# A change to a kernel

A Trainium2 kernel in raw Bass. Each change is traced through the code before it is run; then its result is given, and at the end why.

## The inputs

The reference program's inputs, by name, type and shape:

~~~text
L0_attn_x: float32 [16, 512, 256]
L0_attn_Wq: float32 [512, 256]
L0_attn_Wkv_down: float32 [64, 256]
L0_attn_Wk_up: float32 [512, 64]
L0_attn_Wv_up: float32 [512, 64]
L0_attn_Wo: float32 [256, 512]
L0_ffn_w_gate: float32 [704, 256]
L0_ffn_w_up: float32 [704, 256]
L0_ffn_w_down: float32 [256, 704]
~~~

## The kernel

This version passes the check below. Parts that the changes do not touch are left out, as marked.

~~~python
from contextlib import ExitStack
import concourse.bass as bass
from concourse import mybir
ALU = mybir.AluOpType
ACT = mybir.ActivationFunctionType
AX = mybir.AxisListType
F32 = mybir.dt.float32
F32R = mybir.dt.float32r
U32 = mybir.dt.uint32
BF16 = mybir.dt.bfloat16
P = 128
BLOCK = 16
EXPONENT = 0x7F800000
MAGIC = 1.5 * 2.0 ** 22
MAGIC_SQUARE = (2.0 ** 22 / 6) ** 0.5
MAGIC_LEAST = 2.0 ** 24 / 3
# ... lines 17 to 21 left out
class At:
    def __init__(self, c, k=0, i=None):
        self.c, self.k, self.i = c, k, i
    def plus(self, d):
        return At(self.c + d, self.k, self.i)
    def over(self, n):
        return At(self.c // n, self.k // n, self.i)
    def times(self, n, d=0):
        return At(self.c * n + d, self.k * n, self.i)
    def value(self):
        return self.c if self.i is None else self.i * self.k + self.c
    def n(self, per=1, add=0):
        return self.times(per, add).value()
    def any(self, per=1, add=0):
        return self.i is not None or self.c * per + add > 0
    def within(self, n):
        return self.i is not None or 0 <= self.c < n
def transformer_layer(nc, x, Wq, Wkv_down, Wk_up, Wv_up, Wo, w_gate, w_up, w_down, out):
    B, T, D = x.shape
    R = Wkv_down.shape[0]
    HD = Wq.shape[0]
    DH = 64
    H = HD // DH
    I = w_gate.shape[0]
    PAIRS = H // 2
    QH = 4
    CH = T // P
    KD = D // P
    HALF = I // 2
    IB = [(a, min(P, HALF - a)) for a in range(0, HALF, P)]
    NB = len(IB)
    SLOTS = B * H
    assert R == DH == 64 and H == 2 * CH and T == 512 and KD == 2 and HALF % BLOCK == 0 and NB == 3
    assert B % 2 == 0 and B >= 6
    with ExitStack() as ctx:
        def sb(name, shape, dt=F32):
            return ctx.enter_context(nc.sbuf_tensor(name, shape, dt))
        def sem(name):
            return ctx.enter_context(nc.semaphore(name))
        x_in = sb("x_in", [P, 2, CH, D])
        acc = sb("acc", [P, 2, CH, D])
        xn = sb("xn", [P, 2, D])
        xq = sb("xq", [P, 2, D])
        xt_hi = sb("xt_hi", [P, 2, 2 * KD, T], F32R)
        xt_lo = sb("xt_lo", [P, 2, 2 * KD, T], F32R)
        lat = sb("lat", [P, 2, T], F32R)
        lat1 = sb("lat1", [R + 1, 2, T], F32R)
# ... lines 69 to 74 stand in the diff
        on_hi = sb("on_hi", [P, PAIRS, T], F32R)
        wq_in = sb("wq_in", [P, CH, D])
        on = sb("on", [P, T])
        inv_b = sb("inv_b", [P, T])
        key_sum = sb("key_sum", [P, 2, T])
# ... lines 80 to 87 stand in the diff
        h_magic = sb("h_magic", [P, HALF], BF16)
        x_magic = sb("x_magic", [P, D], BF16)
        NBH, NBX = HALF // BLOCK, D // BLOCK
        h_small = sb("h_small", [P, 2, 4, NBH])
        x_small = sb("x_small", [P, 2, 4, NBX])
        wgu_hi = sb("wgu_hi", [P, KD, 2 * I], F32R)
        wgu_lo = sb("wgu_lo", [P, KD, 2 * I], F32R)
        wd_hi = sb("wd_hi", [P, 2, NB, D], F32R)
        wd_lo = sb("wd_lo", [P, 2, NB, D], F32R)
# ... lines 97 to 102 left out
        ident = sb("ident", [P, P])
        row_max = sb("row_max", [P, 2, CH])
        neg_max = sb("neg_max", [CH, 2, P], F32R)
# ... lines 106 to 131 left out
        m0, m1, m2 = psum("m0"), psum("m1"), psum("m2")
# ... lines 133 to 144 left out
        wq_done = sem("wq_done")
        w_psum = sem("w_psum")
# ... lines 147 to 149 left out
        x_norm_done = sem("x_norm_done")
        x_square = sem("x_square")
        x_magic_done = sem("x_magic_done")
        x_round = sem("x_round")
# ... lines 154 to 157 left out
        xn_done = sem("xn_done")
        xt_psum = sem("xt_psum")
        xt_hi_done = sem("xt_hi_done")
        xt_lo_done = sem("xt_lo_done")
        lat_psum = sem("lat_psum")
        lat_hi_done = sem("lat_hi_done")
        lat_lo_done = sem("lat_lo_done")
        ltok_psum = sem("ltok_psum")
        ltok_part = sem("ltok_part")
        ltok_done = sem("ltok_done")
# ... lines 168 to 173 stand in the diff
        neg_done = sem("neg_done")
        neg_placed = [sem(f"neg_placed{b}") for b in range(2)]
        st_psum = sem("st_psum")
        exp_done = sem("exp_done")
        pv_done = sem("pv_done")
        sum_step = sem("sum_step")
        den_psum = sem("den_psum")
        inv_done = sem("inv_done")
# ... lines 182 to 189 left out
        silu_done = sem("silu_done")
        hid_done = sem("hid_done")
        h_scales = sem("h_scales")
        h_norm_done = sem("h_norm_done")
        h_square = sem("h_square")
        h_magic_done = sem("h_magic_done")
        h_round = sem("h_round")
        h_grid = sem("h_grid")
        hq_done = sem("hq_done")
        ht_psum = sem("ht_psum")
        ht_hi_done = sem("ht_hi_done")
# ... lines 201 to 206 stand in the diff
        def next_chunk(t):
            n = t.plus(11).over(2)
            return n if t.c % 2 and n.within(B * CH) else None
        def norm_chunk(t):
            return next_chunk(t.plus(1))
        def q_pair(t):
            m = t.plus(3).over(2)
            return m if t.c % 2 and m.within(B * PAIRS) else None
# ... lines 215 to 217 left out
        def ltok_seq(t):
            s = t.over(H).plus(1)
            return s if t.c % H == 6 and s.within(B) else None
        def weighed_pair(t):
            m = t.plus(-2).over(2)
            return m if t.c % 2 == 0 and m.within(B * PAIRS) else None
        def scaled_pair(t):
            m = t.plus(-3).over(2)
# ... lines 226 to 247 stand in the diff
        def early_jobs():
            yield ("lat", None, P, KD * P, wl_hi[:, :, :].rearrange("p k c -> p (k c)"),
                   wl_lo[:, :, :].rearrange("p k c -> p (k c)"), 1.0)
            for k in range(KD):
                yield ("qk", k, P, H * R, wqk_hi[:, k, :], wqk_lo[:, k, :], DH ** -0.5)
# ... lines 253 to 271 left out
        EARLY = list(early_jobs())
        JOBS = EARLY + list(late_jobs())
        WBANKS = [st[0], st[1], po, m0]
        LOWS = [sum(job[5] is not None for job in JOBS[:n]) for n in range(len(JOBS) + 1)]
        def lead_work(t):
            i = t.c + len(LEAD)
            quants = (min(2 * i, len(WQUANT)), min(2 * i + 2, len(WQUANT)))
            last = [0] * 7 + [len(EARLY)] + [len(EARLY) + 8] * 2 + [len(JOBS)] * 2
            return range(*quants), range(last[i - 1] if i else 0, last[i])
        WQUANT = []
        for w in (gate_w, up_w):
            WQUANT += [(w[:, n, :], min(P, I - n * P), D) for n in range(NR)]
        for n in range(KD):
            WQUANT += [(down_w[:, n, j * HALF:(j + 1) * HALF], P, HALF) for j in range(2)]
        block = ctx.enter_context(nc.Block())
        @block.sync
        def _(sp):
# ... lines 289 to 296 stand in the diff
            for n, (dst, src) in enumerate(((gate_w, w_gate), (up_w, w_up))):
                sp.dma_start(dst[:, 0:I // P, :], src[0:full, :].rearrange("(n p) d -> p n d", p=P)).then_inc(f_loaded[n], 16)
                sp.dma_start(dst[0:I - full, I // P, :], src[full:I, :]).then_inc(f_loaded[n], 16)
            for c in range(1, CH):
                load_x(At(0), c)
            sp.dma_start(wq_w, Wq.rearrange("(n p) d -> p n d", p=P)).then_inc(w_loaded, 16)
            sp.dma_start(wo_w, Wo.rearrange("(n p) e -> p n e", p=P)).then_inc(w_loaded, 16)
            for u in range(2):
                sp.dma_start(latw[u * R:(u + 1) * R, :], Wkv_down).then_inc(w_loaded, 16)
            sp.wait_ge(zeroed, 1)
# ... lines 307 to 310 left out
            sp.dma_start(down_w, w_down.rearrange("(n p) i -> p n i", p=P)).then_inc(f_loaded[2], 16)
            def slot(t):
                m = weighed_pair(t)
                if m is not None:
                    sp.wait_ge(inv_done, m.n(1, 1))
                    sp.dma_start(inv_rows[m.c % 2].rearrange("v (p j) -> (v p) j", p=R), inv_den[:, m.c % 2, :]).then_inc(inv_stored, 16)
                u = t.plus(1)
                if u.within(SLOTS):
                    sp.wait_ge(neg_done, u.n(1, 1))
                    sp.dma_start(q_lo[R:R + 1, u.c % QH, :].bitcast(F32), neg_max[:, u.c % 2, :].bitcast(F32)).then_inc(neg_placed[u.c % 2], 16)
                if m is not None:
                    sp.wait_ge(inv_stored, m.n(16, 16))
                    for v in range(2):
                        sp.dma_start(inv_b[v * R:(v + 1) * R, :],
                                     inv_rows[m.c % 2, v:v + 1, :].broadcast_to([R, T])).then_inc(inv_spread, 16)
                m = wov_half(t.plus(-1))
                if m is not None:
                    s, j = m.over(2), m.c % 2
                    if t.i is None:
# ... lines 330 to 338 stand in the diff
                for j in range(2):
                    sp.wait_ge(out_stored[b][j], 16 * B // 2)
        @block.gpsimd
        def _(pool):
            pool.memset(pflat[:, NR * D + KD * I:NR * D + KD * I + 2 * PAIRS * P], 0.0).then_inc(zeroed, 1)
            pool.memset(ident[:, :], 0.0).then_inc(const_ready, 1)
# ... lines 345 to 354 left out
            def weight_norm(q):
                w, rows, cols = WQUANT[q]
                if q >= 2:
                    pool.wait_ge(wq_done, q - 1)
# ... lines 359 to 372 left out
            def add_keys(t, kc):
                total, last = key_sum[:, t.c % 2, :], probs[:, t.c % 2, kc, :]
# ... lines 375 to 383 left out
            def slot(t):
                w = t.plus(-1)
                if w.within(SLOTS):
                    add_keys(w, 3)
                m = split_pair(t)
                if m is not None:
                    pool.wait_ge(on_hi_done, m.n(1, 1))
                    pool.tensor_tensor(on_lo[:, m.c % PAIRS, :], on[:, :], on_hi[:, m.c % PAIRS, :].bitcast(F32),
                                       ALU.subtract).then_inc(on_lo_done, 1)
                if w.within(SLOTS):
                    pool.wait_ge(h_round, w.n(1, 1))
                    if w.any(1, -1):
                        pool.wait_ge(ht_psum, w.n(1, -1))
                    pool.tensor_tensor(h_norm[:, :], h_norm[:, :], h_magic[:, :], ALU.subtract).then_inc(h_grid, 1)
                    pool.wait_ge(h_grid, w.n(1, 1))
                    times_blocks(hq[:, w.c % 2, 0:HALF], h_norm[:, :], h_small[:, w.c % 2, 1, :]).then_inc(hq_done, 1)
                n = norm_chunk(w)
                if n is not None:
                    pool.wait_ge(x_round, n.n(1, 1))
                    if n.any(1, -1):
                        pool.wait_ge(xt_psum, n.n(1, -1))
                    pool.tensor_tensor(x_norm[:, :], x_norm[:, :], x_magic[:, :], ALU.subtract).then_inc(x_grid, 1)
                    pool.wait_ge(x_grid, n.n(1, 1))
                    times_blocks(xq[:, n.c % 2, :], x_norm[:, :], x_small[:, n.c % 2, 1, :]).then_inc(xq_done, 1)
                n = norm_chunk(t)
                if n is not None:
                    pool.wait_ge(stats_step, n.n(4, 4))
                    pool.tensor_tensor(rstd[:, n.c % 2, 1:2], rstd[:, n.c % 2, 0:1], minus_half[:, :],
                                       ALU.pow).then_inc(rstd_step, 1)
                if t.i is None and t.c < 0:
                    weights(t, 0)
                if t.within(SLOTS):
                    if t.any():
                        pool.wait_ge(hq_done, t.n())
                    pool.wait_ge(h_scales, t.n(SCALE_STEPS, SCALE_STEPS))
                    times_blocks(h_norm[:, :], hid[:, t.c % 2, :], h_small[:, t.c % 2, 3, :]).then_inc(h_norm_done, 1)
                if n is not None:
                    if n.any():
                        pool.wait_ge(xq_done, n.n())
                    pool.wait_ge(x_scales, n.n(SCALE_STEPS, SCALE_STEPS))
                    times_blocks(x_norm[:, :], xn[:, n.c % 2, :], x_small[:, n.c % 2, 3, :]).then_inc(x_norm_done, 1)
                if t.i is None and t.c < 0:
                    weights(t, 1)
                if t.within(SLOTS):
                    add_keys(t, 1)
                    add_keys(t, 2)
# ... lines 430 to 432 left out
        def _(act):
            def jobs(numbers):
                for n in numbers:
                    _, _, rows, cols, hi, _, factor = JOBS[n]
                    act.wait_ge(w_psum, n + 1)
                    act.activation(hi, WBANKS[n % 4][0:rows, 0:cols], ACT.Copy, scale=factor).then_inc(w_hi_done, 1)
            def weights(t, half):
                for q in lead_work(t)[0][half:half + 1]:
# ... lines 441 to 443 left out
                    act.activation(square, w_set(q)[0:rows, 0:cols], ACT.Square, scale=MAGIC_SQUARE).then_inc(w_square, 1)
# ... lines 445 to 447 left out
                    act.activation(w_magic[0:rows, q % 2, 0:cols], square, ACT.Copy, bias=MAGIC_LEAST).then_inc(w_magic_done, 1)
            def slot(t):
                def exp(kc):
                    if t.within(SLOTS):
                        act.wait_ge(st_psum, t.n(CH, kc + 1))
                        if t.over(2).any(CH, kc + 1 - CH):
                            act.wait_ge(pv_done, t.over(2).n(CH, kc + 1 - CH))
# ... lines 455 to 460 stand in the diff
                    if m.over(PAIRS).any(2):
                        act.wait_ge(wov_psum, m.over(PAIRS).n(2))
                    act.activation(on_hi[:, m.c % PAIRS, :], on[:, :], ACT.Copy).then_inc(on_hi_done, 1)
                if t.within(SLOTS):
                    act.wait_ge(gate_psum, t.n(1, 1))
                    if t.any(1, -1):
                        act.wait_ge(h_norm_done, t.n(1, -1))
                    act.activation(hid[:, t.c % 2, :], m0[:, 0:HALF], ACT.Tanh, scale=0.5).then_inc(tanh_done, 1)
                u = t.plus(1)
                if u.within(SLOTS):
# ... lines 471 to 491 stand in the diff
                    act.activation(lat[:, s.c % 2, :], m1[:, :], ACT.Copy).then_inc(lat_hi_done, 1)
                    act.activation(lat1[0:R, s.c % 2, :], m1[0:R, :], ACT.Copy).then_inc(lat_hi_done, 1)
# ... lines 494 to 511 stand in the diff
                    act.wait_ge(xt_psum, n.n(1, 1))
                    act.activation(xt_hi[:, b, :, c * P:(c + 1) * P], m2[:, :].rearrange("p (k q) -> p k q", k=2 * KD),
                                   ACT.Copy).then_inc(xt_hi_done, 1)
# ... lines 515 to 521 stand in the diff
                jobs(lead_work(t)[1])
                slot(t)
                weights(t, 1)
            all_slots(act, slot)
        @block.vector
        def _(dve):
# ... lines 528 to 537 left out
            def to_grid(a, e, step, done):
# ... lines 539 to 542 left out
                dve.tensor_tensor(a, a, e, ALU.add).then_inc(step, 1)
            def jobs(numbers):
                for n in numbers:
                    _, _, rows, cols, hi, lo, factor = JOBS[n]
                    if lo is not None:
                        dve.wait_ge(w_hi_done, n + 1)
                        dve.scalar_tensor_tensor(lo, WBANKS[n % 4][0:rows, 0:cols], factor, hi.bitcast(F32),
                                                 ALU.mult, ALU.subtract).then_inc(w_lo_done, 1)
# ... lines 551 to 562 left out
            def weights(t, half):
                for q in lead_work(t)[0][half:half + 1]:
# ... lines 565 to 569 left out
                    dve.tensor_tensor(ratio, ratio, w_magic[0:rows, q % 2, 0:cols], ALU.add).then_inc(w_round, 1)
            def slot(t):
                m = weighed_pair(t)
                if m is not None:
# ... lines 574 to 576 left out
                    dve.reciprocal(inv_den[:, m.c % 2, :], m2[:, 0:T // R]).then_inc(inv_done, 1)
                n = norm_chunk(t)
                if n is not None:
                    s, c, b = n.over(CH), n.c % CH, n.c % 2
                    chunk = x_in[:, s.c % 2, c, :]
                    dve.wait_ge(x_loaded[s.c % 2][c], s.over(2).n(16, 16))
# ... lines 583 to 587 left out
                    dve.tensor_tensor(rstd[:, b, 0:1], mean_var[:, b, 1:2], rstd[:, b, 0:1], ALU.add).then_inc(stats_step, 1)
                if t.i is None and t.c < 0:
                    weights(t, 0)
                if t.within(SLOTS):
                    h = hid[:, t.c % 2, :]
                    dve.wait_ge(tanh_done, t.n(1, 1))
# ... lines 594 to 604 stand in the diff
                    dve.tensor_tensor(h, h, m1[:, 0:HALF], ALU.mult).then_inc(hid_done, 1)
                if t.within(SLOTS):
                    dve.wait_ge(hid_done, t.n(1, 1))
                    if t.any(1, -1):
                        dve.wait_ge(hq_done, t.n(1, -1))
                    scales(h, h_small[:, t.c % 2, :, :], h_scales, t)
                m = scaled_pair(t)
                if m is not None:
                    dve.wait_ge(inv_spread, m.n(32, 32))
                    dve.wait_ge(pv_done, m.n(CH, CH))
                    if m.any():
                        dve.wait_ge(on_hi_done, m.n())
                        dve.wait_ge(on_lo_done, m.n())
# ... lines 618 to 635 stand in the diff
                        dve.wait_ge(xt_psum, n.n(1, -1))
                    dve.tensor_scalar(xn[:, b, :], chunk, mean_var[:, b, 0:1], rstd[:, b, 1:2],
                                      ALU.subtract, ALU.mult).then_inc(xn_done, 1)
                    dve.wait_ge(xn_done, n.n(1, 1))
                    if n.any(1, -1):
                        dve.wait_ge(xq_done, n.n(1, -1))
                    scales(xn[:, b, :], x_small[:, b, :, :], x_scales, n)
                s = lat_seq(t)
                if s is not None:
                    dve.wait_ge(lat_hi_done, s.n(2, 1))
                    low = lat[R:P, s.c % 2, :]
# ... lines 647 to 657 stand in the diff
                if m is not None:
# ... lines 659 to 665 stand in the diff
                    c, v = m.c % CH, m.over(CH).c % 2
                    dve.wait_ge(xt_hi_done, m.n(1, 1))
                    dve.tensor_tensor(xt_lo[:, v, :, c * P:(c + 1) * P], m2[:, :].rearrange("p (k q) -> p k q", k=2 * KD),
                                      xt_hi[:, v, :, c * P:(c + 1) * P].bitcast(F32), ALU.subtract).then_inc(xt_lo_done, 1)
                s = ltok_seq(t)
# ... lines 671 to 686 stand in the diff
            dve.memset(wd_hi[:, :, NB - 1, :].bitcast(F32), 0.0).then_inc(ones_ready, 1)
            dve.memset(wd_lo[:, :, NB - 1, :].bitcast(F32), 0.0).then_inc(ones_ready, 1)
            for t in LEAD:
                js = lead_work(t)[1]
                jobs(js)
                slot(t)
            all_slots(dve, slot)
        @block.tensor
        def _(pe):
            def limbs(dst, terms):
                ms = [m for lh, ll, rh, rl in terms for m in ((lh, rh), (lh, rl), (ll, rh))]
                for n, (a, b) in enumerate(ms):
                    last = pe.matmul(dst, a, b, start=(n == 0), stop=(n == len(ms) - 1))
                return last
# ... lines 701 to 707 left out
            def jobs(numbers):
                for n in numbers:
# ... lines 710 to 714 left out
                    if n in QUANTS:
                        pe.wait_ge(wq_done, QUANTS[n])
# ... lines 717 to 719 left out
                    if kind == "gu":
                        w, k, a, rows = index
                        for r in range(0, rows, P):
                            m = min(P, rows - r)
                            last = pe.transpose(bank[:, r:r + m], w[0:m, a + r // P, k * P:(k + 1) * P], ident[0:m, 0:m])
                    elif kind == "down":
                        a, w = index
                        for k in range(KD):
                            last = pe.transpose(bank[0:w, k * P:(k + 1) * P], down_w[:, k, a:a + w], ident[:, :])
                    elif kind == "lat":
                        for k in range(KD):
                            last = pe.transpose(bank[:, k * P:(k + 1) * P], latw[:, k * P:(k + 1) * P], ident[:, :])
                    elif kind == "qk":
                        for m in range(PAIRS):
                            last = pe.matmul(bank[:, m * P:(m + 1) * P], wq_w[:, m, index * P:(index + 1) * P],
                                             wk_bd[:, m, :], start=True, stop=True)
                    elif kind == "wo_t":
                        for m in range(2):
                            for k in range(KD):
                                last = pe.transpose(bank[:, m * D + k * P:m * D + (k + 1) * P],
                                                    wo_w[:, k, (index + m) * P:(index + m + 1) * P], ident[:, :])
                    else:
                        pe.wait_ge(w_hi_done, n - 1)
                        for m in range(2):
# ... lines 744 to 802 stand in the diff
                    keys = slice(kc * P, (kc + 1) * P)
                    pe.matmul(st[kc % 2][:, :], lat[:, s.c % 2, keys], q_hi[:, h, :], start=True, stop=False)
                    pe.matmul(st[kc % 2][:, :], lat1[:, s.c % 2, keys], q_lo[:, h, :], start=False, stop=True).then_inc(st_psum, 1)
            def weigh(t):
                m = weighed_pair(t)
                if m is not None:
# ... lines 809 to 811 left out
                    pe.wait_ge(ltok_done, s.n(1, 1))
                    for kc in range(CH):
                        pe.wait_ge(exp_done, m.n(2 * CH, CH + kc + 1))
                        for v in range(2):
                            last = pe.matmul(po[v * R:(v + 1) * R, :], lat_tok[:, s.c % 2, kc, 0:R], probs[:, v, kc, :],
                                             start=(kc == 0), stop=(kc == CH - 1))
                        last.then_inc(pv_done, 1)
                    m2_free(t.plus(-1))
                    pe.wait_ge(sum_step, m.n(2 * (CH - 1), 2 * (CH - 1)))
                    for j in range(T // R):
                        for v in range(2):
                            last = pe.matmul(m2[v * R:(v + 1) * R, j:j + 1],
                                             key_sum[:, v, :].rearrange("p (q j) -> p q j", j=T // R)[:, :, j],
                                             lat_tok[:, s.c % 2, 0, R:R + 1], start=True, stop=True)
                    last.then_inc(den_psum, 1)
            def slot(t):
                weigh(t)
# ... lines 829 to 873 stand in the diff
                        m1_free(t.plus(-1))
                        m1_free(t.plus(-2))
                if s is not None:
                    b = s.c % 2
# ... lines 878 to 883 stand in the diff
                    limbs(m1[:, :], [(wqk_hi[:, k, cols], wqk_lo[:, k, cols], xt_hi[:, b, k, :], xt_lo[:, b, k, :])
# ... lines 885 to 896 stand in the diff
                    for c in range(2):
                        tok = slice((2 * (m.c % 2) + c) * P, (2 * (m.c % 2) + c + 1) * P)
                        last = limbs(m0[:, c * D:(c + 1) * D], [(on_hi[:, p, tok], on_lo[:, p, tok], wov_hi[:, p, :], wov_lo[:, p, :])
# ... lines 900 to 912 stand in the diff
                if n is not None:
                    pe.wait_ge(xn_done, n.n(1, 1))
                    pe.wait_ge(xq_done, n.n(1, 1))
                    for v, src in enumerate((xn, xq)):
                        for k in range(KD):
# ... lines 918 to 928 stand in the diff
                if t.c == -4:
                    pe.wait_ge(ones_ready, 5)
                slot(t)
            pe.wait_ge(w_hi_done, len(JOBS))
            pe.wait_ge(w_lo_done, LOWS[-1])
            all_slots(pe, slot)
# ... lines 935 to 951 left out
~~~

## The check

Each version is built for the chip and then run in the instruction-level simulator with its race detector on. The run must end, and the outputs must be finite and agree with the reference within bounds. A version can fail by a data race, a semaphore race, a deadlock, NaN or inf, wrong values, a read of memory that it has not written, or a refusal by the build. The simulator fills memory that was never written with NaN and refuses most reads of bytes that still belong to an earlier tile.

## Change 1, to the kernel above

~~~diff
--- before.py
+++ after.py
@@ -69,6 +69,8 @@
         lat_tok = sb("lat_tok", [P, 2, CH, R + 2])
         q_hi = sb("q_hi", [P, QH, T], F32R)
         q_lo = sb("q_lo", [R + 1, QH, T], F32R)
+        qp_hi = sb("qp_hi", [P, T], F32R)
+        qp_lo = sb("qp_lo", [P, T], F32R)
         with nc.sbuf_tensor("weights_in", [P, 3 * CH * T], F32) as stage:
             pflat = stage[:, :]
         probs = sb("probs", [P, 2, CH, T])
@@ -80,8 +82,8 @@
         on_lo = sb("on_lo", [P, PAIRS, T], F32R)
         hid = sb("hid", [P, 2, HALF])
         hq = sb("hq", [P, 2, NB * P])
-        ht_hi = sb("ht_hi", [P, 2, NB, P], F32R)
-        ht_lo = sb("ht_lo", [P, 2, NB, P], F32R)
+        ht_hi = sb("ht_hi", [P, 4, NB, P], F32R)
+        ht_lo = sb("ht_lo", [P, 4, NB, P], F32R)
         h_norm = sb("h_norm", [P, HALF])
         x_norm = sb("x_norm", [P, D])
         w_magic = sb("w_magic", [P, 2, HALF], BF16)
@@ -168,6 +170,7 @@
         q_psum = sem("q_psum")
         q_hi_done = sem("q_hi_done")
         q_lo_done = sem("q_lo_done")
+        q_placed = [sem(f"q_placed{b}") for b in range(2)]
         mx_psum = sem("mx_psum")
         mx_taken = sem("mx_taken")
         mt_psum = sem("mt_psum")
@@ -201,6 +204,7 @@
         ht_lo_done = sem("ht_lo_done")
         down_psum = sem("down_psum")
         down_taken = sem("down_taken")
+        res_loaded = [sem(f"res_loaded{c}") for c in range(CH)]
         wov_psum = sem("wov_psum")
         out_done = sem("out_done")
         out_stored = [[sem(f"out_stored{b}{j}") for j in range(2)] for b in range(2)]
@@ -226,22 +230,20 @@
             return m if t.c % 2 and m.within(B * PAIRS) else None
         def split_pair(t):
             return weighed_pair(t.plus(-2))
+        def down_chunk(t):
+            n = t.plus(-5).over(2)
+            return n if t.c % 2 and n.within(B * CH) else None
         def wov_half(t):
             s = t.over(H).plus(-1)
             m = s.times(2, t.c % H - 2)
             return m if t.c % H in (2, 3) and m.within(B * 2) else None
         LEAD = [At(c) for c in range(-12, 0)]
-        TAIL = [At(SLOTS + c) for c in range(5)]
+        TAIL = [At(SLOTS + c) for c in range(6)]
         def lead_slots(slot):
             for t in LEAD:
                 slot(t)
         def all_slots(eng, slot):
-            for c in range(2 * H):
-                slot(At(c))
-            with eng.Fori(1, B // 2 - 1) as i:
-                for c in range(2 * H):
-                    slot(At(c, 2 * H, i))
-            for c in range(SLOTS - 2 * H, SLOTS):
+            for c in range(SLOTS):
                 slot(At(c))
             for t in TAIL:
                 slot(t)
@@ -289,8 +291,8 @@
             def load_x(s, c):
                 if s.i is None and s.c == 1 and c == 0:
                     sp.wait_ge(w_psum, len(EARLY))
-                if s.i is None and s.c >= 2:
-                    sp.wait_ge(down_taken, s.plus(-2).n(H, 2 * c + 1))
+                if s.c >= 2:
+                    sp.wait_ge(xn_done, s.plus(-2).n(CH, c + 1))
                 sp.dma_start(x_in[:, s.c % 2, c, :], x[s.value(), c * P:(c + 1) * P, :]).then_inc(x_loaded[s.c % 2][c], 16)
             load_x(At(0), 0)
             full = (I // P) * P
@@ -330,9 +332,29 @@
                         sp.wait_ge(out_done, m.n(1, 1))
                     sp.dma_start(out[s.value(), j * 2 * P:(j + 1) * 2 * P, :].rearrange("(c p) d -> p c d", p=P),
                                  acc[:, s.c % 2, 2 * j:2 * j + 2, :]).then_inc(out_stored[s.c % 2][j], 16)
-                s = t.plus(-3).over(H).plus(2)
-                if t.c % 2 and s.plus(-1).within(B - 1):
-                    load_x(s, (t.c - 3) % H // 2)
+                m = q_pair(t)
+                if m is not None:
+                    place = q_placed[m.c % 2]
+                    sp.wait_ge(q_hi_done, m.n(1, 1))
+                    for u in range(2):
+                        for v in range(2):
+                            sp.dma_start(q_hi[v * R:(v + 1) * R, 2 * m.c % QH + u, :].bitcast(F32),
+                                         qp_hi[u * R:(u + 1) * R, :].bitcast(F32)).then_inc(place, 16)
+                    sp.wait_ge(q_lo_done, m.n(1, 1))
+                    for u in range(2):
+                        sp.dma_start(q_lo[0:R, 2 * m.c % QH + u, :].bitcast(F32), qp_lo[u * R:(u + 1) * R, :].bitcast(F32)).then_inc(place, 16)
+                d = t.over(2)
+                if t.c % 2 == 0 and d.within(B * CH):
+                    s, c = d.over(CH), d.c % CH
+                    if d.c == 0:
+                        sp.wait_ge(w_psum, len(JOBS))
+                        sp.wait_ge(wq_done, len(WQUANT))
+                    if s.c >= 2:
+                        sp.wait_ge(out_stored[s.c % 2][c // 2], s.over(2).n(16))
+                    sp.dma_start(acc[:, s.c % 2, c, :], x[s.value(), c * P:(c + 1) * P, :]).then_inc(res_loaded[c], 16)
+                n = t.plus(17).over(2)
+                if t.c % 2 and 2 * CH <= n.c < B * CH:
+                    load_x(n.over(CH), n.c % CH)
             lead_slots(slot)
             all_slots(sp, slot)
             for b in range(2):
@@ -455,6 +477,18 @@
                         if kc == 0 and t.any(CH - 1, 1 - CH):
                             act.wait_ge(sum_step, t.n(CH - 1, 1 - CH))
                         act.activation(probs[:, t.c % 2, kc, :], st[kc % 2][:, :], ACT.Exp).then_inc(exp_done, 1)
+                w = t.plus(-1)
+                if w.within(SLOTS):
+                    act.wait_ge(h_norm_done, w.n(1, 1))
+                    act.activation(hid[:, w.c % 2, :], h_norm[:, :], ACT.Square, scale=MAGIC_SQUARE).then_inc(h_square, 1)
+                    act.wait_ge(h_square, w.n(1, 1))
+                    act.activation(h_magic[:, :], hid[:, w.c % 2, :], ACT.Copy, bias=MAGIC_LEAST).then_inc(h_magic_done, 1)
+                n = norm_chunk(w)
+                if n is not None:
+                    act.wait_ge(x_norm_done, n.n(1, 1))
+                    act.activation(xq[:, n.c % 2, :], x_norm[:, :], ACT.Square, scale=MAGIC_SQUARE).then_inc(x_square, 1)
+                    act.wait_ge(x_square, n.n(1, 1))
+                    act.activation(x_magic[:, :], xq[:, n.c % 2, :], ACT.Copy, bias=MAGIC_LEAST).then_inc(x_magic_done, 1)
                 m = split_pair(t)
                 if m is not None:
                     act.wait_ge(on_done, m.n(1, 1))
@@ -471,21 +505,16 @@
                     act.wait_ge(mt_psum, u.n(1, 1))
                     if u.over(2).any(16):
                         act.wait_ge(neg_placed[u.c % 2], u.over(2).n(16))
-                    act.activation(neg_max[:, u.c % 2, :], m2[0:CH, 0:P], ACT.Copy, scale=-1.0).then_inc(neg_done, 1)
+                    act.activation(neg_max[:, u.c % 2, :], m2[0:CH, NB * P:(NB + 1) * P], ACT.Copy, scale=-1.0).then_inc(neg_done, 1)
                 u = t.plus(-2)
                 if u.within(SLOTS):
                     act.wait_ge(ht_psum, u.n(1, 1))
-                    act.activation(ht_hi[:, u.c % 2, :, :], m2[:, 0:NB * P].rearrange("p (k q) -> p k q", k=NB),
+                    act.activation(ht_hi[:, u.c % 4, :, :], m2[:, 0:NB * P].rearrange("p (k q) -> p k q", k=NB),
                                    ACT.Copy).then_inc(ht_hi_done, 1)
                 exp(0)
                 exp(1)
                 exp(2)
                 exp(3)
-                if t.within(SLOTS):
-                    act.wait_ge(h_norm_done, t.n(1, 1))
-                    act.activation(hid[:, t.c % 2, :], h_norm[:, :], ACT.Square, scale=MAGIC_SQUARE).then_inc(h_square, 1)
-                    act.wait_ge(h_square, t.n(1, 1))
-                    act.activation(h_magic[:, :], hid[:, t.c % 2, :], ACT.Copy, bias=MAGIC_LEAST).then_inc(h_magic_done, 1)
                 s = lat_seq(t)
                 if s is not None:
                     act.wait_ge(lat_psum, s.n(1, 1))
@@ -494,18 +523,9 @@
                 m = q_pair(t)
                 if m is not None:
                     act.wait_ge(q_psum, m.n(1, 1))
-                    if m.any(2 * CH, -2 * CH):
-                        act.wait_ge(st_psum, m.n(2 * CH, -2 * CH))
-                    for u in range(2):
-                        for v in range(2):
-                            act.activation(q_hi[v * R:(v + 1) * R, 2 * m.c % QH + u, :], m1[u * R:(u + 1) * R, :],
-                                           ACT.Copy).then_inc(q_hi_done, 1)
-                n = norm_chunk(t)
-                if n is not None:
-                    act.wait_ge(x_norm_done, n.n(1, 1))
-                    act.activation(xq[:, n.c % 2, :], x_norm[:, :], ACT.Square, scale=MAGIC_SQUARE).then_inc(x_square, 1)
-                    act.wait_ge(x_square, n.n(1, 1))
-                    act.activation(x_magic[:, :], xq[:, n.c % 2, :], ACT.Copy, bias=MAGIC_LEAST).then_inc(x_magic_done, 1)
+                    if m.any(1, -1):
+                        act.wait_ge(q_placed[m.plus(-1).c % 2], m.plus(-1).over(2).n(6 * 16, 6 * 16))
+                    act.activation(qp_hi[:, :], m1[:, :], ACT.Copy).then_inc(q_hi_done, 1)
                 n = next_chunk(t)
                 if n is not None:
                     c, b = n.c % CH, n.over(CH).c % 2
@@ -515,7 +535,7 @@
                 s = ltok_seq(t)
                 if s is not None:
                     act.wait_ge(ltok_psum, s.n(1, 1))
-                    act.activation(lat_tok[:, s.c % 2, :, 0:R], m2[:, :].rearrange("p (c r) -> p c r", c=CH)[:, :, 0:R],
+                    act.activation(lat_tok[:, s.c % 2, :, 0:R], m1[:, :].rearrange("p (c r) -> p c r", c=CH)[:, :, 0:R],
                                    ACT.Copy).then_inc(ltok_part, 1)
             for t in LEAD:
                 weights(t, 0)
@@ -594,11 +614,21 @@
                     dve.scalar_tensor_tensor(h, h, 1.0, m0[:, 0:HALF], ALU.add, ALU.mult).then_inc(silu_done, 1)
                 max_rows(t, 0)
                 max_rows(t, 1)
+                w = t.plus(-1)
+                r = norm_chunk(w)
+                if w.within(SLOTS):
+                    dve.wait_ge(h_norm_done, w.n(1, 1))
+                    dve.wait_ge(h_magic_done, w.n(1, 1))
+                    dve.tensor_tensor(h_norm[:, :], h_norm[:, :], h_magic[:, :], ALU.add).then_inc(h_round, 1)
+                if r is not None:
+                    dve.wait_ge(x_norm_done, r.n(1, 1))
+                    dve.wait_ge(x_magic_done, r.n(1, 1))
+                    dve.tensor_tensor(x_norm[:, :], x_norm[:, :], x_magic[:, :], ALU.add).then_inc(x_round, 1)
                 u = t.plus(-2)
                 if u.within(SLOTS):
                     dve.wait_ge(ht_hi_done, u.n(1, 1))
-                    dve.tensor_tensor(ht_lo[:, u.c % 2, :, :], m2[:, 0:NB * P].rearrange("p (k q) -> p k q", k=NB),
-                                      ht_hi[:, u.c % 2, :, :].bitcast(F32), ALU.subtract).then_inc(ht_lo_done, 1)
+                    dve.tensor_tensor(ht_lo[:, u.c % 4, :, :], m2[:, 0:NB * P].rearrange("p (k q) -> p k q", k=NB),
+                                      ht_hi[:, u.c % 4, :, :].bitcast(F32), ALU.subtract).then_inc(ht_lo_done, 1)
                 if t.within(SLOTS):
                     dve.wait_ge(up_psum, t.n(1, 1))
                     dve.wait_ge(silu_done, t.n(1, 1))
@@ -618,18 +648,12 @@
                     dve.tensor_tensor(on[:, :], po[:, :], inv_b[:, :], ALU.mult).then_inc(on_done, 1)
                 max_rows(t, 2)
                 max_rows(t, 3)
-                if u.within(SLOTS):
-                    s, c, j = u.over(H), u.c % H // 2, u.c % 2
-                    a = acc[:, s.c % 2, c, :]
-                    dve.wait_ge(down_psum, u.n(1, 1))
-                    if j:
-                        dve.wait_ge(down_taken, u.n())
-                        before = a
-                    else:
-                        if s.over(2).any(16):
-                            dve.wait_ge(out_stored[s.c % 2][c // 2], s.over(2).n(16))
-                        before = x_in[:, s.c % 2, c, :]
-                    dve.tensor_tensor(a, m0[:, 0:D], before, ALU.add).then_inc(down_taken, 1)
+                d = down_chunk(t)
+                if d is not None:
+                    a = acc[:, d.over(CH).c % 2, d.c % CH, :]
+                    dve.wait_ge(res_loaded[d.c % CH], d.over(CH).n(16, 16))
+                    dve.wait_ge(down_psum, d.n(1, 1))
+                    dve.tensor_tensor(a, m0[:, 0:D], a, ALU.add).then_inc(down_taken, 1)
                 if n is not None:
                     dve.wait_ge(rstd_step, n.n(1, 1))
                     if n.any(1, -1):
@@ -647,11 +671,8 @@
                     dve.tensor_tensor(low, m1[R:P, :], low.bitcast(F32), ALU.subtract).then_inc(lat_lo_done, 1)
                 m = q_pair(t)
                 if m is not None:
-                    for v in range(2):
-                        h = 2 * m.c % QH + v
-                        dve.wait_ge(q_hi_done, m.n(4, 2 * v + 2))
-                        dve.tensor_tensor(q_lo[0:R, h, :], m1[v * R:(v + 1) * R, :], q_hi[v * R:(v + 1) * R, h, :].bitcast(F32),
-                                          ALU.subtract).then_inc(q_lo_done, 1)
+                    dve.wait_ge(q_hi_done, m.n(1, 1))
+                    dve.tensor_tensor(qp_lo[:, :], m1[:, :], qp_hi[:, :].bitcast(F32), ALU.subtract).then_inc(q_lo_done, 1)
                 if t.i is None and t.c < 0:
                     weights(t, 1)
                 m = wov_half(t)
@@ -659,7 +680,7 @@
                     s, j = m.over(2), m.c % 2
                     a = acc[:, s.c % 2, 2 * j:2 * j + 2, :].rearrange("p c d -> p (c d)")
                     dve.wait_ge(wov_psum, m.n(1, 1))
-                    dve.wait_ge(down_taken, s.n(H, H))
+                    dve.wait_ge(down_taken, m.n(2, 2))
                     dve.tensor_tensor(a, m0[:, :], a, ALU.add).then_inc(out_done, 1)
                 m = next_chunk(t)
                 if m is not None:
@@ -671,16 +692,8 @@
                 if s is not None:
                     whole = lat_tok[:, s.c % 2, :, 0:R]
                     dve.wait_ge(ltok_part, s.n(1, 1))
-                    dve.tensor_tensor(whole, m2[:, :].rearrange("p (c r) -> p c r", c=CH)[:, :, R:P], whole,
+                    dve.tensor_tensor(whole, m1[:, :].rearrange("p (c r) -> p c r", c=CH)[:, :, R:P], whole,
                                       ALU.add).then_inc(ltok_done, 1)
-                if t.within(SLOTS):
-                    dve.wait_ge(h_norm_done, t.n(1, 1))
-                    dve.wait_ge(h_magic_done, t.n(1, 1))
-                    dve.tensor_tensor(h_norm[:, :], h_norm[:, :], h_magic[:, :], ALU.add).then_inc(h_round, 1)
-                if n is not None:
-                    dve.wait_ge(x_norm_done, n.n(1, 1))
-                    dve.wait_ge(x_magic_done, n.n(1, 1))
-                    dve.tensor_tensor(x_norm[:, :], x_norm[:, :], x_magic[:, :], ALU.add).then_inc(x_round, 1)
             dve.memset(lat1[R:R + 1, :, :].bitcast(F32), 1.0).then_inc(ones_ready, 1)
             dve.memset(hq[:, :, HALF:NB * P], 0.0).then_inc(ones_ready, 1)
             dve.memset(lat_tok[:, :, :, R:R + 2], 1.0).then_inc(ones_ready, 1)
@@ -744,59 +757,64 @@
                             last = pe.matmul(bank[:, m * D:(m + 1) * D], wv_bd[:, index + m, :], wo_t[:, index + m, :],
                                              start=True, stop=True)
                     last.then_inc(w_psum, 1)
+            def m0_free(t):
+                if wov_half(t) is not None:
+                    pe.wait_ge(out_done, wov_half(t).n(1, 1))
+                elif down_chunk(t) is not None:
+                    pe.wait_ge(down_taken, down_chunk(t).n(1, 1))
+                elif t.within(SLOTS):
+                    pe.wait_ge(silu_done, t.n(1, 1))
             def m1_free(t):
                 if q_pair(t) is not None:
-                    pe.wait_ge(q_hi_done, q_pair(t).n(4, 4))
-                    pe.wait_ge(q_lo_done, q_pair(t).n(2, 2))
+                    pe.wait_ge(q_lo_done, q_pair(t).n(1, 1))
+                elif ltok_seq(t) is not None:
+                    pe.wait_ge(ltok_done, ltok_seq(t).n(1, 1))
                 elif lat_seq(t) is not None:
                     pe.wait_ge(lat_hi_done, lat_seq(t).n(2, 2))
                     pe.wait_ge(lat_lo_done, lat_seq(t).n(1, 1))
                 elif t.within(SLOTS):
                     pe.wait_ge(hid_done, t.n(1, 1))
+            def turned_taken(t):
+                if t.plus(1).within(SLOTS):
+                    pe.wait_ge(neg_done, t.n(1, 2))
+                if t.plus(-2).within(SLOTS):
+                    pe.wait_ge(ht_lo_done, t.n(1, -1))
             def m2_free(t):
                 if next_chunk(t) is not None:
-                    pe.wait_ge(xt_hi_done, next_chunk(t).n(1, 1))
                     pe.wait_ge(xt_lo_done, next_chunk(t).n(1, 1))
-                elif ltok_seq(t) is not None:
-                    pe.wait_ge(ltok_done, ltok_seq(t).n(1, 1))
-                elif t.plus(-2).within(SLOTS):
-                    pe.wait_ge(ht_hi_done, t.n(1, -1))
-                    pe.wait_ge(ht_lo_done, t.n(1, -1))
-                elif t.plus(1).within(SLOTS):
-                    pe.wait_ge(neg_done, t.n(1, 2))
-            def m2_begun(t):
-                if weighed_pair(t) is not None:
-                    pe.wait_ge(inv_done, weighed_pair(t).n(1, 1))
                 else:
-                    m2_free(t.plus(-1))
+                    turned_taken(t)
             def query_scores(t, qc):
                 u = t.plus(2)
                 if u.within(SLOTS):
                     s, m = u.over(H), u.over(2)
                     if qc == 0:
-                        pe.wait_ge(q_hi_done, m.n(4, 2 * (u.c % 2) + 2))
+                        pe.wait_ge(q_placed[m.c % 2], m.over(2).n(6 * 16, 6 * 16))
                         pe.wait_ge(lat_hi_done, s.n(2, 2))
                         pe.wait_ge(lat_lo_done, s.n(1, 1))
                     if u.any(CH, qc - 1):
                         pe.wait_ge(mx_taken, u.n(CH, qc - 1))
                     pe.matmul(mx[qc % 2][:, :], q_hi[:, u.c % QH, qc * P:(qc + 1) * P], lat[:, s.c % 2, :],
                               start=True, stop=True).then_inc(mx_psum, 1)
-            def turn_hidden(t):
-                u = t.plus(-2)
+            def turn(t):
+                u, w = t.plus(-2), t.plus(1)
+                if u.within(SLOTS) or w.within(SLOTS):
+                    if weighed_pair(t) is not None:
+                        pe.wait_ge(inv_done, weighed_pair(t).n(1, 1))
+                    else:
+                        m2_free(t.plus(-1))
                 if u.within(SLOTS):
-                    if t.plus(1).within(SLOTS):
-                        pe.wait_ge(neg_done, t.n(1, 2))
-                    else:
-                        m2_begun(t)
                     pe.wait_ge(hq_done, u.n(1, 1))
                     for k in range(NB):
                         last = pe.transpose(m2[:, k * P:(k + 1) * P], hq[:, u.c % 2, k * P:(k + 1) * P], ident[:, :])
                     last.then_inc(ht_psum, 1)
+                if w.within(SLOTS):
+                    pe.wait_ge(mx_taken, w.n(CH, CH))
+                    pe.transpose(m2[0:CH, NB * P:(NB + 1) * P], row_max[:, w.c % 2, :], ident[:, :]).then_inc(mt_psum, 1)
             def key_scores(t, kc):
                 if t.within(SLOTS):
                     s, h = t.over(H), t.c % QH
                     if kc == 0:
-                        pe.wait_ge(q_lo_done, t.n(1, 1))
                         pe.wait_ge(neg_placed[t.c % 2], t.over(2).n(16, 16))
                     if t.any(CH, kc - 1):
                         pe.wait_ge(exp_done, t.n(CH, kc - 1))
@@ -829,45 +847,36 @@
                 if t.within(SLOTS):
                     s, c, j = t.over(H), t.c % H // 2, t.c % 2
                     b, tok = s.c % 2, slice(c * P, (c + 1) * P)
-                    if wov_half(t.plus(-1)) is not None:
-                        pe.wait_ge(out_done, wov_half(t.plus(-1)).n(1, 1))
-                    if t.any(1, -2):
-                        pe.wait_ge(down_taken, t.n(1, -2))
+                    m0_free(t.plus(-1))
                     cols = slice(j * HALF, (j + 1) * HALF)
                     limbs(m0[:, 0:HALF], [(xt_hi[:, b, KD + k, tok], xt_lo[:, b, KD + k, tok], wgu_hi[:, k, cols],
                                            wgu_lo[:, k, cols]) for k in range(KD)]).then_inc(gate_psum, 1)
                 query_scores(t, 0)
                 query_scores(t, 1)
-                u = t.plus(1)
-                if u.within(SLOTS):
-                    m2_begun(t)
-                    pe.wait_ge(mx_taken, u.n(CH, CH))
-                    pe.transpose(m2[0:CH, 0:P], row_max[:, u.c % 2, :], ident[:, :]).then_inc(mt_psum, 1)
+                turn(t)
                 if t.within(SLOTS):
                     m1_free(t.plus(-1))
                     cols = slice(I + j * HALF, I + (j + 1) * HALF)
                     limbs(m1[:, 0:HALF], [(xt_hi[:, b, KD + k, tok], xt_lo[:, b, KD + k, tok], wgu_hi[:, k, cols],
                                            wgu_lo[:, k, cols]) for k in range(KD)]).then_inc(up_psum, 1)
                 key_scores(t, 0)
-                turn_hidden(t)
                 key_scores(t, 1)
                 query_scores(t, 2)
                 query_scores(t, 3)
-                u = t.plus(-2)
-                if u.within(SLOTS):
+                d = down_chunk(t)
+                if d is not None:
                     if t.within(SLOTS):
                         pe.wait_ge(silu_done, t.n(1, 1))
                     else:
-                        if u.any():
-                            pe.wait_ge(down_taken, u.n())
-                    pe.wait_ge(ht_lo_done, u.n(1, 1))
-                    b, j = u.c % 2, u.c % 2
-                    limbs(m0[:, 0:D], [(ht_hi[:, b, k, :], ht_lo[:, b, k, :], wd_hi[:, j, k, :], wd_lo[:, j, k, :])
-                                       for k in range(NB)]).then_inc(down_psum, 1)
+                        m0_free(t.plus(-1))
+                        m0_free(t.plus(-2))
+                    pe.wait_ge(ht_lo_done, d.n(2, 2))
+                    limbs(m0[:, 0:D], [(ht_hi[:, u.c % 4, k, :], ht_lo[:, u.c % 4, k, :], wd_hi[:, j, k, :], wd_lo[:, j, k, :])
+                                       for j, u in enumerate((d.times(2), d.times(2, 1))) for k in range(NB)]).then_inc(down_psum, 1)
                 key_scores(t, 2)
                 key_scores(t, 3)
                 s = lat_seq(t)
-                if s is not None or q_pair(t) is not None:
+                if s is not None or q_pair(t) is not None or ltok_seq(t) is not None:
                     if t.within(SLOTS):
                         pe.wait_ge(hid_done, t.n(1, 1))
                     else:
@@ -878,6 +887,12 @@
                     pe.wait_ge(xt_lo_done, s.n(CH, CH))
                     limbs(m1[:, :], [(wl_hi[:, k, :], wl_lo[:, k, :], xt_hi[:, b, k, :], xt_lo[:, b, k, :])
                                      for k in range(KD)]).then_inc(lat_psum, 1)
+                s = ltok_seq(t)
+                if s is not None:
+                    pe.wait_ge(lat_lo_done, s.n(1, 1))
+                    for c in range(CH):
+                        last = pe.transpose(m1[:, c * P:(c + 1) * P], lat[:, s.c % 2, c * P:(c + 1) * P].bitcast(F32), ident[:, :])
+                    last.then_inc(ltok_psum, 1)
                 m = q_pair(t)
                 if m is not None:
                     b, cols = m.over(PAIRS).c % 2, slice(m.c % PAIRS * P, (m.c % PAIRS + 1) * P)
@@ -885,12 +900,12 @@
                                      for k in range(KD)]).then_inc(q_psum, 1)
                 m = wov_half(t)
                 if m is not None:
-                    if t.within(SLOTS):
-                        pe.wait_ge(down_taken, t.n(1, -1))
+                    if down_chunk(t) is not None:
+                        pe.wait_ge(down_taken, down_chunk(t).n(1, 1))
+                    elif t.within(SLOTS):
+                        pe.wait_ge(silu_done, t.n(1, 1))
                     else:
-                        pe.wait_ge(down_taken, SLOTS)
-                    if m.any():
-                        pe.wait_ge(out_done, m.n())
+                        m0_free(t.plus(-1))
                     s = m.over(2)
                     pe.wait_ge(on_hi_done, s.n(PAIRS, PAIRS))
                     pe.wait_ge(on_lo_done, s.n(PAIRS, PAIRS))
@@ -900,13 +915,9 @@
                                                                 for p in range(PAIRS)])
                     last.then_inc(wov_psum, 1)
                 n = next_chunk(t)
-                s = ltok_seq(t)
-                if n is not None or s is not None:
-                    if t.plus(-2).within(SLOTS):
-                        pe.wait_ge(ht_hi_done, t.n(1, -1))
-                        pe.wait_ge(ht_lo_done, t.n(1, -1))
-                    elif t.plus(1).within(SLOTS):
-                        pe.wait_ge(neg_done, t.n(1, 2))
+                if n is not None:
+                    if t.plus(-2).within(SLOTS) or t.plus(1).within(SLOTS):
+                        turned_taken(t)
                     else:
                         m2_free(t.plus(-1))
                         m2_free(t.plus(-2))
@@ -918,11 +929,6 @@
                             last = pe.transpose(m2[:, (v * KD + k) * P:(v * KD + k + 1) * P],
                                                 src[:, n.c % 2, k * P:(k + 1) * P], ident[:, :])
                     last.then_inc(xt_psum, 1)
-                if s is not None:
-                    pe.wait_ge(lat_lo_done, s.n(1, 1))
-                    for c in range(CH):
-                        last = pe.transpose(m2[:, c * P:(c + 1) * P], lat[:, s.c % 2, c * P:(c + 1) * P].bitcast(F32), ident[:, :])
-                    last.then_inc(ltok_psum, 1)
             pe.wait_ge(const_ready, 3)
             for t in LEAD:
                 jobs(lead_work(t)[1])
~~~

### Trace

1. Diff in order.
 - SBUF: adds `qp_hi`, `qp_lo` ([P, T]) and gives `ht_hi`, `ht_lo` four buffers.
 - Semaphores: adds `q_placed` (2) and `res_loaded` (4).
 - Slots: adds `down_chunk`, makes TAIL six slots, and fully unrolls `all_slots`.
 - sync: `load_x` now waits on `xn_done`. Q limbs go by DMA from `qp_*` to `q_hi`/`q_lo`. The residual goes by DMA into `acc`. The condition for loading x changes.
 - scalar: the square and magic steps move to the next slot. `neg_max` reads m2 columns NB*P on. Q is one copy. The `lat_tok` copy reads m1.
 - vector: rounding moves a slot later. `ht_lo` is indexed modulo 4. The down add runs once per chunk. The Q low limb is one subtract.
 - tensor: the free helpers are rewritten. `turn` joins the two transposes, down accumulates six blocks in one group, and the latent transposes go to m1.

2. Space. `qp_*` add 2 x 2048 = 4096 bytes per partition. `ht_*` add 2 x 2 x 3 x 128 x 4 = 6144. Growth is 10240 bytes. Several allocations are in left-out lines, so the total cannot be formed. The printed shapes do not force an overflow.

3. m2 layout. With NB = 3, hidden transposes take columns 0 to 383 and the row maxima take 384 to 511. That is 512 fp32, one 2 KiB bank. Both are transposes, whose outputs are not accumulated, so a `first_mm` clearing bits loses no partial sum. `turn(t)` waits for `inv_done` or `m2_free(t.plus(-1))` before either write. The next-chunk transposes go through `turned_taken(t)`, which waits for `neg_done` t+2 and `ht_lo_done` t-1. The reads of both column ranges are therefore finished.

4. Q path. Pair m is produced at t = 2m-3. Does the DMA overwrite a `q_hi` head still in use? Pair 2 reuses heads 0 and 1, and its matmul is at t = 1. It follows `key_scores(1, 3)` on the tensor queue. MATMULs complete in program order by the Trainium skill's TensorE page, so `q_psum` = 3 covers those reads. The DMA waits for `q_hi_done`, which waits for `q_psum`. The removed `st_psum` wait is covered.

5. `q_placed` counts. Each pair makes 4 + 2 = 6 DMAs, 96 increments. For m = 0 and 1 the tensor engine waits for 96, and for m = 2 it waits for 192. For m >= 2 the scalar engine waits for the whole of pair m-1 before writing `qp_hi` for m, and for m = 1 it waits for `q_psum` = 2, which the tensor engine raises after its own wait for pair 0 in `query_scores(-2, 0)`, so pair m+2 cannot add to a semaphore while pair m is in flight. The vector write of `qp_lo` follows `q_hi_done` for m and so the same waits. Closed.

6. Down projection. Chunk d is at t = 2d+5 and uses hidden slots 2d and 2d+1, buffers 0,1 or 2,3. At t = 5 the `ht_lo_done` wait is 2. Slot 2's `ht` is written at t = 4 to buffer 2, not 0. Slot 4's write, at t = 6 into buffer 0, waits for `ht_psum` 5, issued by the tensor engine after the down matmuls of t = 5. Chunk B*CH-1 falls at SLOTS+3, within the six tail slots.

7. Residual. At t = 0 sync loads chunk 0 into `acc`, and the vector engine waits for `res_loaded[0]` >= 16 at t = 5. For s = 2 the sync wait on `out_stored` is 16. Each `res_loaded[c]` gets one increment per sequence. The successive loads are far apart and separated by the out-stored chain.

8. x loads. Old condition: `s = t.plus(-3).over(H).plus(2)` with `s.plus(-1).within(B - 1)`. At t = -5: -8 // 8 + 2 = 1, admitted, c = 0. At t = -3, -1 and 1 it gives s = 1 with c = 1, 2, 3. At t = 3 it gives s = 2. So the old loop itself loads sequence 1.

9. New condition: `n = t.plus(17).over(2)` and `2 * CH <= n.c < B * CH`, that is n >= 8. t = -11 gives 3, t = -9 gives 4, t = -3 gives 7: all rejected. t = -1 gives n = 8, sequence 2, chunk 0. t = 7 gives n = 12, sequence 3, chunk 0. Chunks 4 to 7, sequence 1, are never asked for here.

10. Is sequence 1 loaded elsewhere? The printed prologue has `load_x(At(0), 0)` and `load_x(At(0), c)` for c in 1 to 3. Lines 307 to 310 are left out and unchanged. If they loaded sequence 1, the passing version would load each of its chunks twice, beside the loop of step 8, and `x_loaded[1][c]` would run 16 ahead of the counts the vector engine uses. The printed special case `s.c == 1 and c == 0` in `load_x` was reached by the old loop at t = -5, and after the change no printed caller reaches it.

11. Consumer. `norm_chunk(t)` is `next_chunk(t.plus(1))`: n = (t+12)//2 for even t. At t = -12, -10, -8, -6 it takes chunks 0 to 3 from sequence 0. At t = -4 it takes n = 4: s = 1, c = 0. The vector engine executes `dve.wait_ge(x_loaded[s.c % 2][c], s.over(2).n(16, 16))`, here `x_loaded[1][0]` >= 16.

12. Can a later load satisfy that wait? Sequence 3's chunk 0 is the next DMA incrementing `x_loaded[1][0]`, at sync slot 7. Before it, `load_x` waits for `xn_done` >= CH*1 + 0 + 1 = 5. The fifth `xn_done` is the vector engine's normalisation of chunk 4, after the blocked wait. Sync also stops sooner: at t = -3 it waits for `q_hi_done` of pair 0, whose matmul is at tensor slot -3. Tensor slot -5 needs `xn_done` 4, produced at vector slot -6, but its slot -3 transposes chunk 4 and the later vector work of slots -4 and -3 never occurs. No load can break the cycle.

13. Earlier failures. Up to t = -5 the new DMAs into `q_hi` and `acc` have not started. The residual load first runs at t = 0. The rounding moved a slot later keeps `h_norm_done`, `h_magic_done`, `h_round`, `h_grid` in order, and x's chain mirrors it, `xq` being free through the `xt_psum` wait. Nothing printed races before the stall.

14. Forecast. The certain fault is the missing load of sequence 1: the vector engine should stop at t = -4 on a semaphore nobody increments and the other engines should stall behind it. The remaining doubt is the left-out lines 307 to 310 and the unformed space total.

Verdict before the run: it deadlocks (chance of passing: 7 in 100).

### Result

The version deadlocked.

~~~text
DeadlockException: Deadlock detected!
simulate(): machine quiescent with 34 timeline(s) still parked — deadlock:
  core 0 I-14755: parked on SemWait { wait: SyncWait { sync_type: semaphore, id: 140, ant_name: Some("lat_lo_done"), wait_mode: sem_ge_imm, wait_value: Some(1), wait_reg: None }, receive_overhead_ns: 29 }
  core 0 I-1617: parked on SemWait { wait: SyncWait { sync_type: semaphore, id: 132, ant_name: Some("stats_step"), wait_mode: sem_ge_imm, wait_value: Some(20), wait_reg: None }, receive_overhead_ns: 35 }
  core 0 I-4653: parked on SemWait { wait: SyncWait { sync_type: semaphore, id: 126, ant_name: Some("x_norm_done"), wait_mode: sem_ge_imm, wait_value: Some(5), wait_reg: None }, receive_overhead_ns: 8 }
[cut]
~~~

## Trying a fix

Steps 9 to 12 found it: the bound `2 * CH` drops sequence 1. `stats_step` 20 and `x_norm_done` 5 both belong to chunk 4, whose vector work never starts; `lat_lo_done` 1 likely follows it in slot -4. The printed message is cut before any `x_loaded` wait. `CH` restores the range.

~~~diff
--- before.py
+++ after.py
@@ -354,5 +354,5 @@
                     sp.dma_start(acc[:, s.c % 2, c, :], x[s.value(), c * P:(c + 1) * P, :]).then_inc(res_loaded[c], 16)
                 n = t.plus(17).over(2)
-                if t.c % 2 and 2 * CH <= n.c < B * CH:
+                if t.c % 2 and CH <= n.c < B * CH:
                     load_x(n.over(CH), n.c % CH)
             lead_slots(slot)
~~~

Chunks 4 to 7 are now asked for at t = -9, -7, -5 and -3, once each, so every `x_loaded[1][c]` gets its first 16. The first load waits for `w_psum` at `len(EARLY)`, reached by tensor jobs before slot -5, which need no earlier sync slot. Chunks 6 and 7 load earlier than before; if left-out staging views keep late weights there, they would race. Later faults hidden by the stall are the other risk. No space is added. Chance of passing: 84 in 100.

The patched version passed the check.

The run confirms that the patched version ends and passes with sequence 1 loaded in the sync slots; it was not run on a chip. The patch cures the fault: it changes which chunks are loaded and leaves every wait in place. It gives up no part of the change. The race that the forecast feared for "Chunks 6 and 7" did not show. The printed lines show no second guard with the same slip.

## Why change 1 failed

The rule comes from the code: a wait needs an increment that is not itself behind that wait. Before the change the old guard protected these lines. It admitted sequence 1 at t = -5, -3, -1 and 1, beside a prologue that prints only `load_x(At(0), ...)`. By the code a chip would stall too (not run).

The trace in hindsight. The forecast was right, and by the real cause: step 9 found the missing loads, and steps 11 and 12 followed them to the stall. One reason in step 12 is false. It explains the sync stop by "its slot -3 transposes chunk 4", but in a tensor slot the Q matmul stands before those transposes. The parked `lat_lo_done` >= 1 likely holds the tensor engine ahead of pair 0's matmul. A reason in step 7 is false too, without effect on the forecast: before a residual load sync waits for `out_stored` only under `if s.c >= 2:`, and then for the sequence two back, so that chain does not separate successive loads on `res_loaded[2]` or on `res_loaded[3]`, and sequence 1's load has no such wait at all. Step 10 left lines 307 to 310 open, and step 2 left the space total open. The results settle both: the build produced a program, and the patched version passes with nothing but the guard changed.

To carry over. When a prefetch loop's guard is rewritten, list the chunks that it and the prologue load and match them against every chunk the consumer waits for, especially the first sequence after the prologue.
